# A change to a kernel

A Trainium2 kernel in raw Bass. Each change is traced through the code before it is run; then its result is given, and at the end why.

## The inputs

From the reference program:

~~~python
kernel_name = 'mk_prb_d1_jaxref_r4_2dd148'
~~~

The reference program's inputs, by name, type and shape:

~~~text
L0_attn_x: float32 [4, 1024, 256]
L0_attn_Wq: float32 [256, 256]
L0_attn_bq: float32 [256]
L0_attn_Wk: float32 [256, 256]
L0_attn_bk: float32 [256]
L0_attn_Wv: float32 [256, 256]
L0_attn_bv: float32 [256]
L0_attn_Wo: float32 [256, 256]
L0_attn_bo: float32 [256]
L0_ffn_router_w: float32 [16, 256]
L0_ffn_router_b: float32 [16]
L0_ffn_w1: float32 [1024, 256]
L0_ffn_b1: float32 [1024]
L0_ffn_w2: float32 [256, 1024]
L0_ffn_b2: float32 [256]
~~~

## The kernel

This version passes the check below. Parts that the changes do not touch are left out, as marked.

~~~python
from contextlib import ExitStack
import numpy as np
import concourse.bass as bass
from concourse import mybir
F32 = mybir.dt.float32
BF16 = mybir.dt.bfloat16
I32 = mybir.dt.int32
ALU = mybir.AluOpType
ACT = mybir.ActivationFunctionType
AX = mybir.AxisListType
P = 128
B, T, D = 4, 1024, 256
H, HD = 16, 16
F, NBLK, TOPK = 1024, 16, 4
NT = T // P
KB = D // P
FB = F // P
GH = 4
NG = H // GH
GROUPS = B * NG
HALF = 512
QTR = 256
VW = HD + 1
OW = 32
NTERM = 6
NPIECE = 3
KROWS = NTERM * HD
SROWS = KROWS + NPIECE
# ... lines 29 to 31 left out
LOWEST = -3e38
EPS = 1e-5
SCALE = 1.0 / float(HD) ** 0.5
# ... lines 35 to 40 left out
UNITS = [(c, j) for c in range(2) for j in range(NT) if j * P < (c + 1) * HALF]
NU = len(UNITS)
# ... lines 43 to 45 left out
BANKS, P_COLS, STACKS = 7, 2304, 3
MOST = 4
RUNS = ((0, 1, 2, 3), (4, 5, 6, 7), (8, 9, 10, 11))
AHEAD = NU * GH + 8
# ... lines 50 to 55 left out
def diagonal(c, j):
    return j * P >= c * HALF
def hid(b, q, *blocks):
    return [("hid", b, q, m) for m in blocks]
def ffn(b, *tiles):
    return [("ffn", b, t, part) for t in tiles for part in range(2)]
# ... lines 62 to 69 left out
COST = {"hid": 2 * 4 * QTR, "masked": 2 * 4 * QTR + QTR, "ffn": FB // 2 * 4 * D, "proj": KB * 4 * HALF, "v": KB * 4 * (D + NBLK),
        "xnT": 4 * 2 * P, "chosenT": NT * P, "out": 4 * 4 * D, "outl": 3 * 4 * D, "maxT": P, "bo": KB * 4 * D}
ON_S = ("xnT", "proj", "v", "hid")
# ... lines 73 to 79 left out
def group_work(b, g):
    more = b + 1 < B
    w = []
    if g == 0:
# ... lines 84 to 86 left out
        else:
            w += after(0, hid(b, 2, *range(FB)) + ffn(b, 4))
        if more:
            w += after(8 if b else 9, xnT_of(b + 1, 0, 1, 2, 3) + proj(b + 1, (0, 0), (0, 1)))
    elif g == 1:
        if more:
            w += after(0, proj(b + 1, (1, 0)))
        if b:
            w += after(2, ffn(b, 0))
        if more:
            w += after(3, proj(b + 1, (1, 1)))
        if b:
            w += after(4, ffn(b, 1) + hid(b, 1, *range(FB)) + ffn(b, 2))
        else:
            w += after(4, ffn(b, 5) + hid(b, 3, 0, 1, 2, 3, 4, 5))
        if more:
            w += after(9, proj(b + 1, (2, 0)))
    elif g == 2:
        if more:
            w += after(0, proj(b + 1, (2, 1)))
        if b:
            w += after(1, ffn(b, 3) + hid(b, 2, 0, 1))
# ... lines 109 to 112 left out
        if b:
            w += after(6, hid(b, 2, 2, 3, 4, 5, 6, 7) + ffn(b, 4, 5))
        else:
            w += after(7, ffn(b, 6))
    else:
        if more:
            w += after(0, values_of(b + 1, *range(NT)))
        if b:
            w += after(0, hid(b, 3, *range(FB)) + ffn(b, 6, 7))
            if not more:
                w += after(9, out_of(b, 0, 1))
        else:
            w += after(6, ffn(b, 7))
    return w
# ... lines 127 to 132 stand in the diff
        w = width(u % NU) // P
        first = min(range(len(owner) - w + 1), key=lambda i: (max(owner[i:i + w]), sum(owner[i:i + w])))
        if u >= 0:
            at.append(first * P)
            over.append(max(owner[first:first + w]))
        owner[first:first + w] = [u] * w
    return at, over
PROBS_AT, PROBS_OVER = regions()
READ = {"ffn": 810, "maxT": 500, "chosenT": 1500, "out": 1450, "outl": 800, "bo": 900,
# ... lines 142 to 148 stand in the diff
        "low": 5100, "xn": 1580, "bias": 5700}
CHAIN = ("sin", "cos", "add", "high", "rest", "mid", "low")
RELOAD = 60000
NORMALISED = {0: 1, 3: 2, 7: 3}
def arrange():
    order, bank, before = [], {}, {}
    clock, free, user, reader = 0, [0] * BANKS, [None] * BANKS, [None] * BANKS
    ready = {"scalar": 0, "vector": 0}
    maxima = [("max", n, j) for n in range(GROUPS) for j in range(NU * GH)]
    scored, maxed, summed, exps, begun = 0, 0, 0, {}, False
# ... lines 159 to 163 left out
    def pool_work(ready, *works):
        pool_todo.extend((ready, what) for what in works)
    def pump():
        nonlocal pool_free
        while pool_todo and pool_free <= clock:
            able = [todo for todo in pool_todo if todo[0] <= clock]
# ... lines 170 to 179 left out
    def engine_of(kind):
        return "scalar" if kind in ON_S or kind == "score" else "vector"
    def may_fill(kind):
        engine = engine_of(kind)
        held = sum(reader[i] == engine and free[i] > clock for i in range(BANKS))
        return min(free) <= clock and held < MOST
    def fill(what, columns):
        nonlocal clock
        at = min(range(BANKS), key=lambda i: free[i])
        clock = max(clock, free[at]) + columns
        if user[at] is not None:
            before[what] = user[at]
        bank[what], user[at], reader[at] = at, what, engine_of(what[0])
        return at
    def read(what, at, columns):
        engine = engine_of(what[0])
        ready[engine] = max(ready[engine], clock + LATE) + columns
        free[at] = ready[engine] + FREED
    def do_max():
        nonlocal maxed, wide
        what = maxima[maxed]
        i, c, w = MAXU[what[2] // GH]
        order.append(what)
        wide = w > P
        maxed += 1
        read(what, fill(what, w), 5 * w // 2 + (160 if i > 3 and c == 0 else 310))
        n, k = (maxed - 1) // (NU * GH), (maxed - 1) % (NU * GH) + 1
        if k in (4 * GH, NU * GH):
            pool_work(ready["vector"], ("split", n, 0 if k == 4 * GH else 1))
    def do_score(n, k, h):
        nonlocal scored, wide
# ... lines 211 to 218 stand in the diff
        return summed + sum(len(run) for run in RUNS if at in run)
    def do_norm():
        chore = next(chore for chore in chores if chore[2][0] == "norm")
        chores.remove(chore)
        chores.insert(0, (0, 0, chore[2]))
        do_chore()
    def do_run():
        nonlocal summed, clock
# ... lines 227 to 229 left out
        clock = max(clock, exps[stop * GH], values_free if summed % NU in (0, 4) else 0) + 500
        for u in range(summed, stop):
            order.append(("pv", u))
            clock += 4 * width(u % NU)
        summed = stop
        if stop % NU in (0, 4):
            chores.append((clock, scored + 8, ("norm", (stop - 1) // NU, 0 if stop % NU else 1)))
    def work_ready(what):
        return what[0] != "ffn" or what[1] == 0 or gated.get((what[1], what[2] // 2, 2 * what[3] + 1), clock + 1) <= clock
    def do_work(works):
        nonlocal clock, wide
        what = works.pop(0)
        while not work_ready(what):
            clock += 50
# ... lines 244 to 246 left out
        if what[0] == "ffn":
            at = fill(what[:3], COST["ffn"])
            free[at] = clock + 4000
# ... lines 250 to 252 left out
            while not work_ready(what):
                clock += 50
                pump()
            order.append(what)
            clock += COST["ffn"]
            read(what, at, READ["ffn"])
            wide = True
            return 2 * COST["ffn"]
        read(what, fill(what, cost(what)), READ[what[0]])
        if what[0] == "chosenT":
            gates[what[1]] = ready["vector"] + GATES
        elif what[0] == "hid" and what[1] and what[3] % 2:
            pool_work(max(ready["scalar"], gates.get(what[1], 0)), ("gate", what[1], what[2], what[3] // 2))
        if what[0] == "out" and what[1] + 1 < B and what[2] % 2:
            pool_work(ready["vector"] + RELOAD, ("bias", what[1] + 1, what[2] // 2))
        if what[0] == "proj" and what[3] == 1 and scored:
            chores.append((ready["scalar"] + FREED, scored + 8, ("turn",) + what[1:3]))
        elif what[0] == "v" and what[2] == NT - 1 and scored:
            chores.append((ready["scalar"] + FREED, scored + 5, ("route", what[1])))
            chores.append((ready["scalar"] + FREED, scored + 9, ("found", what[1])))
        return cost(what)
    def chore_ready():
        able = [chore for chore in chores if chore[0] <= clock]
        return able and (ready["vector"] <= clock or any(due <= scored for _, due, _ in able))
    def do_chore():
        nonlocal values_free
        able = [chore for chore in chores if chore[0] <= clock]
        late = [chore for chore in able if chore[1] <= scored]
        chore = (late or able)[0]
# ... lines 282 to 285 left out
        what = chore[2]
        order.append(what)
        ready["vector"] = max(ready["vector"], clock)
        if what[0] == "norm":
            values_free = ready["vector"] + CHORE["norm"] + FREED
        ready["vector"] += CHORE[what[0]]
        if what[0] == "turn":
            pool_work(ready["vector"], *((step,) + what[1:] for step in CHAIN))
        elif what[0] == "newton" and not any(chore[2] == what for chore in chores):
            pool_work(ready["vector"], *(("xn", what[1], t) for t in range(NT)))
    def turn_ready():
        return bool(to_turn) and split.get(to_turn[0], clock + 1) <= clock
    def do_turn():
        work = to_turn.pop(0)
        do_work([("maxT",) + work])
        placed[work] = ready["vector"] + PLACE
    def max_ready():
        return maxed < len(maxima) and maxed < scored + AHEAD and may_fill("max")
    def wide_max_ready():
        return max_ready() and MAXU[maxima[maxed][2] // GH][2] > P
    def score_ready(n, k):
        if k in (0, 4) and placed.get((n, k // 4), clock + 1) > clock:
            return False
        return may_fill("score")
# ... lines 310 to 313 left out
    pool_work(clock + 40000, *((step, 0, r) for r in (2, 3) for step in CHAIN[3:]))
    works = ffn(0, 0, 1) + hid(0, 1, *range(FB)) + ffn(0, 2, 3)
    while maxed < 16 or not score_ready(0, 0):
# ... lines 317 to 323 left out
        else:
            clock += 50
    for n in range(GROUPS):
        later = group_work(n // NG, n % NG)
        if n in NORMALISED:
            b = NORMALISED[n]
            steps = [("stats", b, t) for t in range(NT)] + [("variance", b), ("guess", b)] + [("newton", b)] * NEWTON
            chores.extend((clock, scored + 2 * j + 2, what) for j, what in enumerate(steps))
# ... lines 332 to 337 stand in the diff
                stop = run_end()
                share = total * (i + 1) / (NU * GH)
                run_ready = scored >= stop * GH
                due = n * NU + k >= stop + 1 or PROBS_OVER[n * NU + k] >= summed
                may_work = works and may_fill(works[0][0]) and work_ready(works[0])
                pump()
                if chore_ready():
                    do_chore()
                if turn_ready():
                    do_turn()
                elif run_ready and (due or exps[stop * GH] <= clock):
# ... lines 349 to 360 left out
                else:
                    clock += 50
        while works:
            do_work(works)
    for what in LAST:
        if what == "run":
            do_run()
        elif what == "norm":
            do_norm()
        else:
            do_work([what])
    pool.extend(what for _, what in pool_todo)
    return order, bank, before, pool
LAST = ["run", "norm"] + [("outl", t) for t in range(NT // 2, NT)]
ORDER, BANK, BEFORE, POOL_ORDER = arrange()
# ... lines 376 to 387 stand in the diff
        def sem(name):
            return ctx.enter_context(nc.semaphore(name))
        banks = ctx.enter_context(nc.psum_tensor("banks", [P, BANKS, HALF], F32))
        o_bank = ctx.enter_context(nc.psum_tensor("o_bank", [P, HALF], F32))
        x_sb = sb("x_sb", [P, NT, D])
        xnT = sb("xnT", [P, 2, KB, T])
        acc = sb("acc", [P, NT, D])
        wq_sb = sb("wq_sb", [P, KB, D])
# ... lines 396 to 400 left out
        bqk_sb = sb("bqk_sb", [P, 2, KB])
        bv_sb = sb("bv_sb", [P, KB])
        rb_sb = sb("rb_sb", [P, NBLK])
        bo_sb = sb("bo_sb", [P, D])
        b1_sb = sb("b1_sb", [P, FB])
        cos_sb = sb("cos_sb", [P, T])
        sin_sb = sb("sin_sb", [P, T])
        ident = sb("ident", [P, P])
# ... lines 409 to 414 stand in the diff
        k_st = sb("k_st", [P, STACKS, GH, T], BF16)
        v_sb = sb("v_sb", [P, 2, NT, H, VW])
        probs = sb("probs", [P, GH, P_COLS])
        hT = sb("hT", [P, FB, QTR])
        rope_sb = sb("rope_sb", [P, 2, 2, T])
        yT = rope_sb[:, 0]
        wo_last = x_sb[:, 0, :]
        sel = gates[0:NBLK, 1, 0:FB // 2, :].rearrange("p a (c m) -> p (a c) m", m=P)
        o_norm = sb("o_norm", [P, 2, HALF])
# ... lines 424 to 426 left out
        chosenT = sb("chosenT", [NBLK, T], BF16)
# ... lines 428 to 438 left out
        recip = sb("recip", [P, HALF // 32])
# ... lines 440 to 454 left out
        mask_in = sem("mask_in")
# ... lines 456 to 462 left out
        s_fill = sem("s_fill")
        s_out = sem("s_out")
        m_fill = sem("m_fill")
        m_out = sem("m_out")
# ... lines 467 to 478 left out
        stacked = [sem(f"stacked{i}") for i in range(STACKS)]
# ... lines 480 to 500 left out
        def _(sp):
            for u in range(NT // 2):
                t = slice(2 * u, 2 * u + 2)
                sp.dma_start(x_sb[:, t, :], x_rows[0][:, t, :]).then_inc((*x_pair_in, x_in)[u], 16)
                if u == 1:
                    sp.dma_start(ident[:], ident_c).then_inc(ident_in, 16)
# ... lines 507 to 510 left out
            sp.dma_start(cos_sb[:], cos_c).then_inc(rope_in, 16)
            sp.dma_start(sin_sb[:], sin_c).then_inc(rope_in, 16)
            sp.dma_start(wv_sb[:, :, 0:D], wvT.rearrange("(k p) n -> p k n", p=P)).then_inc(wv_in, 16)
            sp.dma_start(wv_sb[:, :, D:D + NBLK], rwT.rearrange("(k p) n -> p k n", p=P)).then_inc(wv_in, 16)
            sp.dma_start(rb_sb[:], rb.partition_broadcast(P)).then_inc(bias_in, 16)
            sp.dma_start(bo_sb[:], bo.partition_broadcast(P)).then_inc(bias_in, 16)
            sp.dma_start(b2_sb, b2.partition_broadcast(P)).then_inc(bias_in, 16)
            sp.dma_start(b1_sb[:], b1).then_inc(bias_in, 16)
            sp.dma_start(bv_sb[:], bv).then_inc(bias_in, 16)
# ... lines 520 to 525 stand in the diff
            def term_rows(b, r, t):
                return term_scratch[b % 2, r, :, :, t].rearrange("c d n -> (c d) n")
            def load_acc(b, h):
                if b:
                    sp.wait_ge(stored[h], b * 16)
                t = slice(h * NT // 2, (h + 1) * NT // 2)
                sp.dma_start(acc[:, t, :], x_rows[b][:, t, :]).then_inc(acc_in[h], 16)
            def load_x(b):
                sp.wait_ge(s_out, S_COUNT["xnT", b - 1, NT // 2 - 1])
                sp.dma_start(x_sb[:], x_rows[b]).then_inc(x_in, 16)
            def store_out(b, h):
                sp.wait_ge(m_out, M_COUNT["out", b, 2 * h + 1])
# ... lines 538 to 551 left out
            def load_first_stack():
                for qk, stack in enumerate((q_st, k_st)):
                    sp.wait_ge(first_out[qk], NTERM * 16)
                    heads = term_scratch[0, qk, 0:GH]
# ... lines 556 to 559 left out
                    for t in range(NTERM):
                        if (Q_PIECE, K_PIECE)[r % 2][t] == piece:
                            sp.dma_start(term_rows(b, r, t), pieces[:, r % 2, piece, :]).then_inc(
                                pieces_out[r // 2], 16)
            def load_stacks(n):
                if n >= GROUPS:
                    return
                b, g = n // NG, n % NG
# ... lines 568 to 574 stand in the diff
            def place_maxima(n, half):
                if n >= GROUPS:
                    return
                sp.wait_ge(m_out, M_COUNT["maxT", n, half])
                if n:
                    sp.wait_ge(max_rows[half], n * 16)
                sp.dma_start(max_scratch[half], max_pcT[:, half, :]).then_inc(max_out[half], 16)
                sp.wait_ge(max_out[half], (n + 1) * 16)
                sp.dma_start(q_st[KROWS:SROWS, n % STACKS, :, half * HALF:(half + 1) * HALF],
                             max_scratch[half].rearrange("(k c i) m -> k c (i m)", k=NPIECE, c=GH)).then_inc(
                                 max_rows[half], 16)
            def store_chosen(b):
                if b >= 3:
                    for buffer in range(2):
                        sp.wait_ge(gates_in[buffer], (b - 2) * 2 * 32)
                sp.wait_ge(m_out, M_COUNT["chosenT", b])
                sp.dma_start(gate_scratch[b % 2], chosenT[:]).then_inc(chosen_out, 16)
            def load_gates(b, q):
                if b == 1 and q == 1:
                    sp.wait_ge(s_out, S_COUNT["hid", 0, 3, FB - 1])
                elif b > 1 or q > 1:
                    sp.wait_ge(gated, (b * 4 + q - 5) * FB // 2)
                if q == 0:
                    sp.wait_ge(chosen_out, b * 16)
                tokens = slice(q * QTR, (q + 1) * QTR)
                for i in range(2):
                    rows = gate_scratch[b % 2].rearrange("(m i) t -> i m t", i=2)[i, :, tokens]
                    sp.dma_start(gates[i * 64:(i + 1) * 64, q % 2], rows.partition_broadcast(64)).then_inc(
                        gates_in[q % 2], 16)
            def store_y(n, c):
# ... lines 605 to 608 left out
                sp.dma_start(y_scratch[b % 2, n % NG, :, c * HALF:(c + 1) * HALF], o_norm[:, c, :]).then_inc(y_out[c], 16)
            def load_y(b, c, first, stop):
                sp.wait_ge(y_out[c], (b * NG + stop) * 16)
                sp.wait_ge(low_done, chain(min(b + 1, B - 1), 2))
                if b:
                    sp.wait_ge(m_fill, M_COUNT["out", b - 1, 3])
                at = first % 2 * GH * HD
                values = y_scratch[b % 2, first:stop, :, c * HALF:(c + 1) * HALF]
                values = values.rearrange("g (h v) q -> (g h) v q", h=GH)[:, 0:HD, :]
                sp.dma_start(yT[at:at + (stop - first) * GH * HD, first // 2, c * HALF:(c + 1) * HALF],
# ... lines 619 to 627 left out
            load_stacks(1)
            place_maxima(0, 0)
            store_pieces(0, 2)
            for b in range(B):
                n = b * NG
                more = b + 1 < B
                place_maxima(n, 1)
                if b == 0:
# ... lines 636 to 649 stand in the diff
                    load_acc(b, 1)
                if b + 2 < B:
                    load_x(b + 2)
                elif not more:
                    sp.wait_ge(s_out, S_COUNT["xnT", B - 1, NT // 2 - 1])
                    sp.dma_start(wo_last, wo_last_c).then_inc(wo_last_in, 16)
                place_maxima(n + 1, 1)
                if b:
                    load_gates(b, 2)
# ... lines 659 to 667 left out
                if b:
                    load_gates(b, 3)
# ... lines 670 to 690 left out
            for u in range(2, 4):
                sp.wait_ge(m_out, M_COUNT["outl", 2 * u + 1])
# ... lines 693 to 697 left out
        def _(pool):
            def rotate(step, b, r):
# ... lines 700 to 705 left out
                else:
                    pool.wait_ge(rotated, chain(b, r) * 2)
                    nc.gpsimd.tensor_tensor(y, y, y2, ALU.add).then_inc(roped, 1)
# ... lines 709 to 729 left out
            def gate(b, q, pair):
                pool.wait_ge(s_out, S_COUNT["hid", b, q, 2 * pair + 1])
# ... lines 732 to 741 left out
            def split_maxima(n, half):
                if n == 0 and half == 0:
                    pool.wait_ge(pad_set, 7)
                pool.wait_ge(m_out, M_COUNT["max", n, (NU if half else 4) * GH - 1])
                if n:
                    pool.wait_ge(m_out, M_COUNT["maxT", n - 1, half])
# ... lines 748 to 759 left out
            def add_biases(b, h):
                t = slice(h * NT // 2, (h + 1) * NT // 2)
                pool.wait_ge(acc_in[h], b * 16 + 16)
                nc.gpsimd.tensor_tensor(acc[:, t, :], acc[:, t, :], bo_sb[:, None, :].broadcast_to([P, NT // 2, D]),
                                        ALU.add).then_inc(acc_ready[h], 1)
# ... lines 765 to 772 left out
            nc.gpsimd.memset(k_st[KROWS:P, :, :, :], 1.0).then_inc(ones_set, 1)
            pool.wait_ge(ones_set, 2)
            pool.wait_ge(bias_in, 16 * 5)
            nc.gpsimd.tensor_copy(bv_wide, bv_sb[:, :, None].broadcast_to([P, KB, P])).then_inc(bv_spread, 1)
            pool.wait_ge(chosen_ready, 1)
            pool.wait_ge(m_out, M_COUNT["bo",])
            nc.gpsimd.tensor_tensor(bo_sb[:], bo_sb[:], b2_sb, ALU.add).then_inc(ones_set, 1)
# ... lines 780 to 800 left out
        def _(act):
            def filled(*what):
                act.wait_ge(s_fill, S_COUNT[what])
                return banks[:, BANK[what], :]
            def first_high_piece(r, c):
                half = slice(c * HALF, (c + 1) * HALF)
# ... lines 807 to 809 left out
            def first_mid_piece(r, c):
                half = slice(c * HALF, (c + 1) * HALF)
# ... lines 812 to 814 left out
            def take_xnT(b, u):
                t = slice(2 * u * P, 2 * (u + 1) * P)
                bank = filled("xnT", b, u)
                nc.scalar.activation(xnT[:, b % 2, :, t], bank.rearrange("p (k n) -> p k n", k=KB),
                                     ACT.Copy).then_inc(s_out, 1)
            def take_projection(b, r, c):
                mb, qk = r // 2, r % 2
                y, _ = rope_pair(r)
                bank = filled("proj", b, r, c)
# ... lines 824 to 828 left out
                nc.scalar.activation(y[:, c * HALF:(c + 1) * HALF], bank, ACT.Identity,
                                     bias=bqk_sb[:, qk, mb:mb + 1]).then_inc(s_out, 1)
            def take_v(b, t):
                bank = filled("v", b, t)
                nc.scalar.activation(v_sb[:, b % 2, t, :, 0:HD], bank[:, 0:D].rearrange("p (h d) -> p h d", h=H),
                                     ACT.Copy)
                nc.scalar.activation(raw_logits[:, t, :], bank[:, D:D + NBLK], ACT.Copy).then_inc(s_out, 1)
            def hidden(b, q, m):
                if m == 0 and (b or q):
                    act.wait_ge(m_fill, M_COUNT[("ffn", b, 2 * q - 1) if q else ("ffn", b - 1, NT - 1)])
                nc.scalar.activation(hT[:, m, :], filled("hid", b, q, m)[:, 0:QTR], ACT.Relu,
                                     bias=b1_sb[:, m:m + 1]).then_inc(s_out, 1)
            def exp(n, k, h):
                c, j = UNITS[k]
                w = (c + 1) * HALF - max(c * HALF, j * P)
# ... lines 844 to 851 stand in the diff
                elif what[0] == "proj":
                    take_projection(*what[1:])
                elif what[0] == "v":
                    take_v(*what[1:])
                elif what[0] == "hid":
                    hidden(*what[1:])
            act.wait_ge(pad_set, 1)
            nc.scalar.activation(warm[:, 1:2], warm[:, 0:1], ACT.Exp)
# ... lines 860 to 882 left out
            for what in STEPS:
                if what[0] == "score":
# ... lines 885 to 888 left out
        def _(pe):
            def free_bank(*what):
                if what in BEFORE:
                    if BEFORE[what] in S_COUNT:
                        pe.wait_ge(s_out, S_COUNT[BEFORE[what]])
                    else:
                        pe.wait_ge(m_out, M_COUNT[BEFORE[what]])
                return banks[:, BANK[what], :]
            def turn_x(b, u):
                pe.wait_ge(xn_ready, b * NT + 2 * u + 2)
                bank = free_bank("xnT", b, u)
                for k in range(KB):
                    for i in range(2):
                        at = (2 * k + i) * P
                        last = nc.tensor.transpose(bank[:, at:at + P], x_sb[:, 2 * u + i, k * P:(k + 1) * P], ident[:])
                last.then_inc(s_fill, 1)
            def project(b, r, c):
                mb, w = r // 2, (wq_sb, wk_sb)[r % 2]
                if r == 0:
                    pe.wait_ge(s_out, S_COUNT["xnT", b, 2 * c + 1])
                bank = free_bank("proj", b, r, c)
                for k in range(KB):
                    last = nc.tensor.matmul(bank, w[:, k, mb * P:(mb + 1) * P],
                                            xnT[:, b % 2, k, c * HALF:(c + 1) * HALF],
                                            start=(k == 0), stop=(k == KB - 1))
                last.then_inc(s_fill, 1)
            def values(b, t):
                bank = free_bank("v", b, t)
                for k in range(KB):
                    last = nc.tensor.matmul(bank[:, 0:D + NBLK], xnT[:, b % 2, k, t * P:(t + 1) * P], wv_sb[:, k, :],
                                            start=(k == 0), stop=(k == KB - 1))
                last.then_inc(s_fill, 1)
            def turn_chosen(b):
                pe.wait_ge(chosen_ready, b + 1)
                bank = free_bank("chosenT", b)
                for t in range(NT):
                    last = nc.tensor.transpose(bank.bitcast(BF16)[0:NBLK, t * P:(t + 1) * P], chosen[:, t, :], identb[:])
                last.then_inc(m_fill, 1)
            def hidden(b, q, m):
                bank = free_bank("hid", b, q, m)
                tokens = slice(q * QTR, (q + 1) * QTR)
                for k in range(KB):
                    last = nc.tensor.matmul(bank[:, 0:QTR], w1_sb[:, k, m * P:(m + 1) * P], xnT[:, b % 2, k, tokens],
                                            start=(k == 0), stop=(b > 0 and k == KB - 1))
                if b == 0:
                    if q == 0 and m == 0:
                        pe.wait_ge(m_out, M_COUNT["chosenT", 0])
                    last = nc.tensor.matmul(bank[:, 0:QTR], sel[:, m, :], chosenT[:, tokens], start=False, stop=True)
                last.then_inc(s_fill, 1)
            def ffn_tile(b, t, part):
                bank = free_bank("ffn", b, t) if part == 0 else banks[:, BANK["ffn", b, t], :]
                for m in range(part * FB // 2, (part + 1) * FB // 2):
                    if t % 2 == 0 and b == 0:
                        pe.wait_ge(s_out, S_COUNT["hid", b, t // 2, m])
                    elif t % 2 == 0 and m % 2 == 0:
                        pe.wait_ge(gated, (b * 4 + t // 2 - 4) * FB // 2 + m // 2 + 1)
                    last = nc.tensor.matmul(bank[:, 0:D], hT[:, m, t % 2 * P:(t % 2 + 1) * P], w2_sb[:, m, :],
                                            start=(m == 0), stop=(m == FB - 1))
                if part == 1:
                    last.then_inc(m_fill, 1)
            def max_unit(n, k, h):
                at = n % STACKS
                if k == 0 and h == 0:
                    pe.wait_ge(stacked[at], (n // STACKS + 1) * STACK_INC)
                i, c, w = MAXU[k]
                bank = free_bank("max", n, k * GH + h)
                nc.tensor.matmul(bank[:, 0:w], q_st[0:KROWS, at, h, i * P:(i + 1) * P],
                                 k_st[0:KROWS, at, h, c * HALF:c * HALF + w], start=True, stop=True).then_inc(m_fill, 1)
            def turn_maxima(n, half):
                pe.wait_ge(max_pcs, 2 * n + half + 1)
                bank = free_bank("maxT", n, half)
                nc.tensor.matmul(bank[:, 0:P], max_pc[:, half, :], identb[:], start=True, stop=True).then_inc(m_fill, 1)
            def biases():
# ... lines 962 to 964 left out
                for k in range(KB):
                    last = nc.tensor.matmul(bank[:, 0:D], bv_wide[:, k, :], wo_sb[:, k, :], start=(k == 0),
                                            stop=(k == KB - 1))
                last.then_inc(m_fill, 1)
            def out_tiles(b, u):
# ... lines 970 to 972 left out
                for i in range(2):
                    t = 2 * u + i
                    for k in range(KB):
                        last = nc.tensor.matmul(bank[:, i * D:(i + 1) * D], yT[:, k, t * P:(t + 1) * P],
                                                wo_sb[:, k, :], start=(k == 0), stop=(k == KB - 1))
                last.then_inc(m_fill, 1)
# ... lines 979 to 985 left out
            def last_out(t):
# ... lines 987 to 990 left out
                    pe.wait_ge(normed, 2 * GROUPS + i // 2)
                nc.tensor.matmul(banks[:, BANK["outl", t], 0:D], o_norm[:, 1, i * P:(i + 1) * P], wo_last, start=False,
                                 stop=True).then_inc(m_fill, 1)
            def score(n, k, h):
                c, j = UNITS[k]
                at = n % STACKS
                q0 = max(c * HALF, j * P)
                w = (c + 1) * HALF - q0
# ... lines 999 to 1015 stand in the diff
                    last = nc.tensor.matmul(o_bank[h * OW:h * OW + VW, q0:HALF], v_sb[:, b % 2, j, g * GH + h, :],
                                            probs[:, h, PROBS_AT[u]:PROBS_AT[u] + HALF - q0], start=(j == 0),
                                            stop=(j == 4 * c + 3), tile_position=(0, h * OW))
                last.then_inc(pv_done, 1)
            def work(what):
                if what[0] == "xnT":
                    turn_x(*what[1:])
                elif what[0] == "proj":
# ... lines 1024 to 1030 left out
                elif what[0] == "ffn":
# ... lines 1032 to 1037 left out
                    out_tiles(*what[1:])
            pe.wait_ge(pad_set, 2)
            for _ in range(WARM):
                nc.tensor.matmul(banks[:, BANKS - 1, :], pieces[:, 0, 0, 0:P], pieces[:, 0, 0, 0:HALF], start=True, stop=True)
            pe.wait_ge(ident_in, 16)
            for what in FIRST:
                if what == ("proj", 0, 0, 0):
                    pe.wait_ge(wqk_in, 32)
# ... lines 1046 to 1052 stand in the diff
            pe.wait_ge(ones_set, 2)
            for what in STEPS:
                if what == ("ffn", 0, 0, 0):
                    pe.wait_ge(w2_in, 16)
                if what == ("pv", 0):
                    pe.wait_ge(pad_set, 7)
                if what[0] == "score":
                    score(*what[1:])
# ... lines 1061 to 1071 left out
        def _(dve):
            ln_steps = [0]
            steps = [0]
            def filled(*what):
                dve.wait_ge(m_fill, M_COUNT[what])
                return banks[:, BANK[what], :]
# ... lines 1078 to 1093 left out
            def ln_variance(first, stop):
# ... lines 1095 to 1099 left out
                ln_link(nc.vector.tensor_scalar(var[:, first:stop], mv[:, first:stop, 1], EPS, None, ALU.add))
            def ln_guess(first, stop):
                t = slice(first, stop)
                ln_link(nc.vector.tensor_scalar(guess[:, t], var[:, t].bitcast(I32), 1, None, ALU.logical_shift_right))
                ln_link(nc.vector.tensor_scalar(rstd[:, t].bitcast(I32), guess[:, t], -1.0, RSQRT_MAGIC,
                                                ALU.mult, ALU.add))
            def ln_newton(first, stop):
# ... lines 1107 to 1109 left out
                ln_link(nc.vector.scalar_tensor_tensor(rstd[:, t], square[:, t], 1.5, rstd[:, t], ALU.add, ALU.mult))
# ... lines 1111 to 1118 left out
            def turn_halves(b, r):
# ... lines 1120 to 1122 left out
                dve.wait_ge(s_out, S_COUNT["proj", b, r, 1])
                nc.vector.stream_shuffle(y2, y, [p ^ (HD // 2) for p in range(32)]).then_inc(turned, 1)
            def first_rotation(r, c):
                half = slice(c * HALF, (c + 1) * HALF)
                y, y2 = (x[:, half] for x in rope_pair(r))
                dve.wait_ge(s_out, S_COUNT["proj", 0, r, c])
# ... lines 1129 to 1131 left out
                nc.vector.tensor_tensor(y, y, y2, ALU.add).then_inc(first_rope, 1)
            def first_remainder(r, c):
                half = slice(c * HALF, (c + 1) * HALF)
# ... lines 1135 to 1137 left out
            def first_low_piece(r, c):
                half = slice(c * HALF, (c + 1) * HALF)
# ... lines 1140 to 1143 left out
            def route_logits(b):
                dve.wait_ge(s_out, S_COUNT["v", b, NT - 1])
                link(nc.vector.tensor_tensor(logits[:, :, 0:NBLK], raw_logits[:],
                                             rb_sb[:, None, :].broadcast_to([P, NT, NBLK]), ALU.add))
                for t in range(NT):
                    last = nc.vector.max(top8[:, t, :], logits[:, t, 0:NBLK])
                link(last)
            def route_top(b):
                link(nc.vector.tensor_copy(top4[:, :, 0:TOPK], top8[:, :, 0:TOPK]))
                for t in range(NT):
                    last = nc.vector.match_replace(marked[:, t, :], top4[:, t, :], logits[:, t, :], -LOWEST)
                link(last)
                nc.vector.tensor_tensor(chosen[:], marked[:, :, 0:NBLK], logits[:, :, 0:NBLK],
                                        ALU.not_equal if b else ALU.is_equal).then_inc(chosen_ready, 1)
            def take_chosen(b):
                bank = filled("chosenT", b)
                if b == 1:
                    dve.wait_ge(s_out, S_COUNT["hid", 0, 3, FB - 1])
                elif b:
                    dve.wait_ge(chosen_out, (b - 1) * 16)
                nc.vector.tensor_copy(chosenT[:], bank.bitcast(BF16)[0:NBLK, :]).then_inc(m_out, 1)
            def max_unit(n, k, h):
                i, c, w = MAXU[k]
                half, at = i // 4, i % 4
                if c == 1:
                    dve.wait_ge(m_out, M_COUNT["max", n, (4 + at) * GH + h])
                bank = filled("max", n, k * GH + h)
                to = row_max[:, n % 2, half, h, at:at + 1]
                if half and c == 0:
                    ins = nc.vector.tensor_reduce(part_max[:, h, at:at + 1], bank[:, 0:w], AX.X, ALU.max)
                else:
                    least = part_max[:, h, at:at + 1] if half else LOWEST
# ... lines 1176 to 1181 stand in the diff
                    dve.wait_ge(max_out[half], n * 16)
                nc.vector.tensor_copy(max_pcT[:, half, :], bank[0:NPIECE * GH * 4, 0:P]).then_inc(m_out, 1)
            def add_ffn(b, t):
                bank = filled("ffn", b, t)
                dve.wait_ge(acc_ready[t // 4], b + 1)
                nc.vector.tensor_tensor(acc[:, t, :], acc[:, t, :], bank[:, 0:D], ALU.add).then_inc(m_out, 1)
            def take_biases():
                bank = filled("bo")
                nc.vector.tensor_tensor(bo_sb[:], bo_sb[:], bank[:, 0:D], ALU.add).then_inc(m_out, 1)
            def normalise(n, c):
                dve.wait_ge(pv_done, n * NU + (NU if c else 4))
# ... lines 1193 to 1197 left out
                link(nc.vector.tensor_tensor(heads[:, :, 0:HD], heads[:, :, 0:HD],
                                             recip[:, :, None].broadcast_to([P, HALF // OW, HD]), ALU.mult))
# ... lines 1200 to 1202 left out
            def normalise_last():
                n = GROUPS - 1
                dve.wait_ge(pv_done, GROUPS * NU)
# ... lines 1206 to 1209 left out
                for part in range(2):
                    q = slice(part * QTR // OW, (part + 1) * QTR // OW)
                    link(nc.vector.tensor_tensor(heads[:, q, 0:HD], heads[:, q, 0:HD],
                                                 recip[:, q, None].broadcast_to([P, QTR // OW, HD]), ALU.mult))
                    q = slice(part * QTR, (part + 1) * QTR)
                    nc.vector.transpose(o_norm[:, 1, q], o_bank[:, q]).then_inc(normed, 1)
            def add_last_out(t):
                bank = filled("outl", t)
                if t % 2 == 0:
                    dve.wait_ge(m_out, M_COUNT["ffn", B - 1, t + 1])
                nc.vector.tensor_tensor(acc[:, t, :], acc[:, t, :], bank[:, 0:D], ALU.add).then_inc(m_out, 1)
            def add_out(b, u):
                bank = filled("out", b, u)
                if u % 2 == 0:
                    dve.wait_ge(m_out, M_COUNT["ffn", b, 2 * u + 3])
                nc.vector.tensor_tensor(acc[:, 2 * u:2 * u + 2, :], acc[:, 2 * u:2 * u + 2, :],
                                        bank.rearrange("p (i n) -> p i n", i=2), ALU.add).then_inc(m_out, 1)
            def take(what):
                if what[0] == "chosenT":
                    take_chosen(*what[1:])
                elif what[0] == "ffn":
# ... lines 1231 to 1242 left out
            nc.vector.memset(pieces[:, 0, 0, 0:HALF], 1.0).then_inc(pad_set, 1)
# ... lines 1244 to 1263 left out
            first_remainder(1, 1)
            first_low_piece(1, 0)
            first_low_piece(1, 1)
            dve.wait_ge(pad_set, 7)
            dve.wait_ge(bias_in, 16 * 5)
            route_logits(0)
            route_top(0)
            take_biases()
# ... lines 1272 to 1281 stand in the diff
                    ln_variance(0, NT)
                elif what[0] == "guess":
                    ln_guess(0, NT)
                elif what[0] == "newton":
                    ln_newton(0, NT)
                elif what[0] == "turn":
                    turn_halves(*what[1:])
                elif what[0] == "route":
                    route_logits(*what[1:])
                elif what[0] == "found":
                    route_top(*what[1:])
                elif what[0] != "ffn" or what[3] == 1:
                    take(what[:3])
def constants():
    theta = np.power(np.float32(2500), (np.float32(-2.0) * np.arange(HD // 2, dtype=np.float32) / np.float32(HD)),
                     dtype=np.float32)
    angle = (np.arange(1, T + 1, dtype=np.float32)[:, None] * theta[None, :]).astype(np.float64)
    lane = np.arange(P) % (HD // 2)
    sign = np.where(np.arange(P) % HD < HD // 2, -1.0, 1.0)
    cos = np.cos(angle).T[lane].astype(np.float32)
    sin = (np.sin(angle).T[lane] * sign[:, None]).astype(np.float32)
    tri = np.zeros((P, HALF), np.float32)
    tri[:, HALF - P:] = np.where(np.arange(P)[None, :] > np.arange(P)[:, None], -BIG, 0.0)
    sel = np.zeros((NBLK, FB, P), np.float32)
    for m in range(FB):
        for i in range(P):
            sel[(m * P + i) // (F // NBLK), m, i] = -BIG
# ... lines 1309 to 1315 stand in the diff
    a = {k: np.asarray(v) for k, v in inputs.items()}
    arrays = {
        "x": a["L0_attn_x"].reshape(B * T, D),
        "wqT": a["L0_attn_Wq"].T, "bq": a["L0_attn_bq"].reshape(KB, P).T, "wkT": a["L0_attn_Wk"].T, "bk": a["L0_attn_bk"].reshape(KB, P).T,
        "wvT": a["L0_attn_Wv"].T, "bv": a["L0_attn_bv"].reshape(KB, P).T, "woT": a["L0_attn_Wo"].T, "bo": a["L0_attn_bo"],
        "rwT": a["L0_ffn_router_w"].T, "rb": a["L0_ffn_router_b"],
        "w1T": a["L0_ffn_w1"].T, "b1": a["L0_ffn_b1"].reshape(FB, P).T, "w2T": a["L0_ffn_w2"].T, "b2": a["L0_ffn_b2"],
    }
    arrays.update(constants())
    wo_last = np.zeros((GH, OW, D), np.float32)
    wo_last[:, :HD] = arrays["woT"][(H - GH) * HD:].reshape(GH, HD, D)
    arrays["wo_last"] = wo_last.reshape(P, D)
    arrays = {f"in_{k}": np.ascontiguousarray(v) for k, v in arrays.items()}
# ... lines 1329 to 1331 left out
    pieces = nc.dram_tensor("term_scratch", [2, 4, P // HD, HD, NTERM, T], BF16, kind="Internal").ap()
    values = nc.dram_tensor("y_scratch", [2, NG, P, T], F32, kind="Internal").ap()
    scratch = nc.dram_tensor("max_scratch", [2, NPIECE * GH * 4, P], BF16, kind="Internal").ap()
    chosen = nc.dram_tensor("gate_scratch", [2, NBLK, T], BF16, kind="Internal").ap()
    out = nc.dram_tensor("out", [B * T, D], F32, kind="ExternalOutput").ap()
    block_kernel(nc, *args, pieces, scratch, values, chosen, out)
    r = _run(nc, [arrays], core_ids=[0])
    return r.results[0]["out"].reshape(B, T, D)
~~~

## The check

Each version is built for the chip and then run in the instruction-level simulator with its race detector on. The run must end, and the outputs must be finite and agree with the reference within bounds. A version can fail by a data race, a semaphore race, a deadlock, NaN or inf, wrong values, a read of memory that it has not written, or a refusal by the build. The simulator fills memory that was never written with NaN and refuses most reads of bytes that still belong to an earlier tile. The race detector takes semaphore waits and drains, with what follows from them, as order. Queue order serves between TensorE's matmuls and transposes, except in the row-tile case below; on another engine it does not order a compute instruction's write after an earlier compute instruction's read, whatever the distance. It also counts as data races, when nothing orders them, two engines on one PSUM bank and 32-partition quadrant, reads included; two matmuls from different row tiles of one tiling mode into one bank and quadrant; and two Pool instructions in which different Q7 cores both read or both write the same 16 partitions, the cores being counted from each operand's start partition. A wait on an engine's compute instruction covers its earlier compute instructions. Most reads of SBUF or PSUM bytes last written under another tensor's name are refused, padding included.

## Change 1, to the kernel above

~~~diff
--- before.py
+++ after.py
@@ -127,6 +127,10 @@
 def width(k):
     c, j = UNITS[k]
     return (c + 1) * HALF - max(c * HALF, j * P)
+def shared(k):
+    return HALF // width(k)
+def masked_late(n, k):
+    return diagonal(*UNITS[k]) and (False)
 def regions():
     owner, at, over = [-4 * NU] * (P_COLS // P), [], []
     for u in range(-3 * NU, GROUPS * NU):
@@ -142,7 +146,7 @@
         "hid": 830, "xnT": 1140, "proj": 1380, "v": 830}
 CHORE = {"norm": 4900, "turn": 2900, "route": 3000, "found": 6000, "stats": 800, "variance": 1800, "guess": 1000,
          "newton": 1450}
-LATE, FREED = 460, 370
+LATE, FREED, HANDED = 460, 370, 420
 SPLIT, PLACE = 1200, 16000
 GATED, GATES = 500, 20000
 POOL = {"gate": 2700, "split": 3600, "sin": 5640, "cos": 5640, "add": 5640, "high": 2500, "rest": 5100, "mid": 2500,
@@ -211,8 +215,13 @@
         what = ("score", n, k, h)
         order.append(what)
         wide = not diagonal(*UNITS[k])
-        scored += 1
-        read(what, fill(what, width(k) + (P if diagonal(*UNITS[k]) else 0)), 11 * width(k) // 5 + 30)
+        scored += shared(k)
+        columns, late = shared(k) * width(k), masked_late(n, k)
+        at = fill(what, columns + (shared(k) * P if diagonal(*UNITS[k]) and not late else 0))
+        if late:
+            ready["vector"] = max(ready["vector"], clock + LATE) + 5 * shared(k) * P // 2 + 180
+            ready["scalar"] = max(ready["scalar"], ready["vector"] + HANDED - LATE)
+        read(what, at, 11 * columns // 5 + 30)
         exps[scored] = free[bank[what]]
     def run_end():
         at = summed % NU
@@ -332,6 +341,8 @@
         total, done = sum(cost(what) for what in works + [what for _, what in later]), 0
         for i in range(NU * GH):
             k, h = i // GH, i % GH
+            if h % shared(k):
+                continue
             while later and later[0][0] <= k:
                 works.append(later.pop(0)[1])
             while True:
@@ -376,12 +387,13 @@
 SPLITS = {what[1:]: i for i, what in enumerate(what for what in POOL_ORDER if what[0] == "split")}
 STEPS = ORDER[len(FIRST):]
 S_ORDER = [what for what in ORDER if what[0] in ON_S + ("score",)]
-M_ORDER = [what[:3] for what in ORDER if what[0] in READ and what[0] not in ON_S and (what[0] != "ffn" or what[3] == 1)
-           or what[0] == "max"]
+M_ORDER = [what if what[0] == "score" else what[:3] for what in ORDER
+           if what[0] in READ and what[0] not in ON_S and (what[0] != "ffn" or what[3] == 1) or what[0] == "max"
+           or what[0] == "score" and masked_late(*what[1:3])]
 S_COUNT = {what: n + 1 for n, what in enumerate(S_ORDER)}
 M_COUNT = {what: n + 1 for n, what in enumerate(M_ORDER)}
 def block_kernel(nc, x, wqT, bq, wkT, bk, wvT, bv, woT, bo, rwT, rb, w1T, b1, w2T, b2,
-                 cos_c, sin_c, ident_c, identb_c, tri_c, sel_c, wo_last_c, term_scratch, max_scratch, y_scratch, gate_scratch, out):
+                 cos_c, sin_c, ident_c, identb_c, tri_c, late_tri_c, sel_c, wo_last_c, term_scratch, max_scratch, y_scratch, gate_scratch, out):
     with ExitStack() as ctx:
         def sb(name, shape, dt=F32):
             return ctx.enter_context(nc.sbuf_tensor(name, shape, dt))
@@ -409,6 +421,7 @@
         identb = sb("identb", [P, P], BF16)
         tri = sb("tri", [P, HALF], BF16)
         tri_k = tri[:, HALF - P:HALF]
+        late_tri = sb("late_tri", [P, P], BF16)
         gates = sb("gates", [P, 2, FB, QTR], BF16)
         pieces = sb("pieces", [P, 2, NPIECE, T], BF16)
         q_st = sb("q_st", [P, STACKS, GH, T], BF16)
@@ -520,6 +533,7 @@
             sp.dma_start(identb[:], identb_c).then_inc(mask_in, 16)
             sp.dma_start(tri[:], tri_c).then_inc(mask_in, 16)
             sp.dma_start(sel, sel_c).then_inc(mask_in, 16)
+            sp.dma_start(late_tri[:], late_tri_c).then_inc(mask_in, 16)
             sp.dma_start(w1_sb[:], w1T.rearrange("(k p) n -> p k n", p=P)).then_inc(w1_in, 16)
             sp.dma_start(w2_sb[:], w2T.rearrange("(k p) n -> p k n", p=P)).then_inc(w2_in, 16)
             sp.dma_start(wo_sb[:], woT.rearrange("(k p) n -> p k n", p=P)).then_inc(wo_in, 16)
@@ -568,7 +582,7 @@
                 mb, at = g // 2, n % STACKS
                 sp.wait_ge(pieces_out[mb], (b + 1) * PIECES_INC)
                 if n >= STACKS:
-                    sp.wait_ge(s_out, S_COUNT["score", n - STACKS, NU - 1, GH - 1])
+                    sp.wait_ge(s_out, S_COUNT["score", n - STACKS, NU - 1, GH - shared(NU - 1)])
                 for qk, stack in enumerate((q_st, k_st)):
                     heads = term_scratch[b % 2, 2 * mb + qk, (g % 2) * GH:(g % 2 + 1) * GH]
                     sp.dma_start(stack[0:KROWS, at], heads.rearrange("c d t n -> (d t) c n")).then_inc(stacked[at], 16)
@@ -636,14 +650,14 @@
                     store_pieces(0, 3)
                 load_stacks(n + 2)
                 if b:
+                    store_chosen(b)
                     store_y(n - 1, 1)
                     load_y(b - 1, 1, 2, 4)
+                    load_gates(b, 0)
+                    load_gates(b, 1)
                 store_y(n, 0)
                 place_maxima(n + 1, 0)
                 if b:
-                    store_chosen(b)
-                    load_gates(b, 0)
-                    load_gates(b, 1)
                     store_out(b - 1, 0)
                     load_acc(b, 0)
                     store_out(b - 1, 1)
@@ -844,8 +858,11 @@
                 u = n * NU + k
                 if h == 0 and PROBS_OVER[u] >= 0:
                     act.wait_ge(pv_done, PROBS_OVER[u] + 1)
-                nc.scalar.activation(probs[:, h, PROBS_AT[u]:PROBS_AT[u] + w], filled("score", n, k, h)[:, 0:w],
-                                     ACT.Exp, scale=SCALE).then_inc(s_out, 1)
+                if masked_late(n, k):
+                    act.wait_ge(m_out, M_COUNT["score", n, k, h])
+                bank = filled("score", n, k, h)[:, 0:shared(k) * w].rearrange("p (h w) -> p h w", w=w)
+                nc.scalar.activation(probs[:, h:h + shared(k), PROBS_AT[u]:PROBS_AT[u] + w], bank, ACT.Exp,
+                                     scale=SCALE).then_inc(s_out, 1)
             def take(what):
                 if what[0] == "xnT":
                     take_xnT(*what[1:])
@@ -999,17 +1016,22 @@
                 if j == 0 and h == 0:
                     pe.wait_ge(max_rows[c], (n + 1) * 16)
                 bank = free_bank("score", n, k, h)
-                last = nc.tensor.matmul(bank[:, 0:w], k_st[0:SROWS, at, h, j * P:(j + 1) * P],
-                                        q_st[0:SROWS, at, h, q0:q0 + w], start=True, stop=not diagonal(c, j))
-                if diagonal(c, j):
-                    last = nc.tensor.matmul(bank[:, 0:P], tri_k, identb[:], start=False, stop=True)
+                bank = bank[:, 0:shared(k) * w].rearrange("p (h w) -> p h w", w=w)
+                mask = diagonal(c, j) and not masked_late(n, k)
+                for i in range(shared(k)):
+                    last = nc.tensor.matmul(bank[:, i], k_st[0:SROWS, at, h + i, j * P:(j + 1) * P],
+                                            q_st[0:SROWS, at, h + i, q0:q0 + w], start=(i == 0),
+                                            stop=i == shared(k) - 1 and not mask)
+                if mask:
+                    last = nc.tensor.matmul(bank[:, :, 0:P], tri_k, identb[:, None, :].broadcast_to([P, shared(k), P]),
+                                            start=False, stop=True)
                 last.then_inc(s_fill, 1)
             def pv(u):
                 n, k = u // NU, u % NU
                 b, g = n // NG, n % NG
                 c, j = UNITS[k]
                 q0 = max(c * HALF, j * P) - c * HALF
-                pe.wait_ge(s_out, S_COUNT["score", n, k, GH - 1])
+                pe.wait_ge(s_out, S_COUNT["score", n, k, GH - shared(k)])
                 if j == 0 and (n or c):
                     pe.wait_ge(normed, 2 * n + c)
                 for h in range(GH):
@@ -1046,7 +1068,7 @@
                 if what == ("v", 0, 0):
                     pe.wait_ge(wv_in, 32)
                 if what == ("chosenT", 0):
-                    pe.wait_ge(mask_in, 48)
+                    pe.wait_ge(mask_in, 64)
                 if what == ("hid", 0, 0, 0):
                     pe.wait_ge(w1_in, 16)
                 work(what)
@@ -1176,6 +1198,12 @@
                     ins = nc.vector.tensor_tensor_reduce(bank[:, 0:w], bank[:, 0:w], tri[:, HALF - w:HALF],
                                                          1.0, least, ALU.add, ALU.max, to)
                 ins.then_inc(m_out, 1)
+            def mask(n, k, h):
+                w = width(k)
+                dve.wait_ge(s_fill, S_COUNT["score", n, k, h])
+                bank = banks[:, BANK["score", n, k, h], 0:shared(k) * w].rearrange("p (h w) -> p h w", w=w)[:, :, 0:P]
+                nc.vector.tensor_tensor(bank, bank, late_tri[:, None, :].broadcast_to([P, shared(k), P]),
+                                        ALU.add).then_inc(m_out, 1)
             def copy_maxima(n, half):
                 bank = filled("maxT", n, half)
                 if n:
@@ -1272,10 +1300,13 @@
             take_chosen(0)
             turn_halves(0, 2)
             turn_halves(0, 3)
-            dve.wait_ge(mask_in, 48)
+            dve.wait_ge(mask_in, 64)
             for what in STEPS:
                 if what[0] == "max":
                     max_unit(what[1], what[2] // GH, what[2] % GH)
+                elif what[0] == "score":
+                    if masked_late(*what[1:3]):
+                        mask(*what[1:])
                 elif what[0] == "stats":
                     ln_stats(*what[1:])
                 elif what[0] == "variance":
@@ -1309,7 +1340,7 @@
     eye = np.eye(P, dtype=np.float32)
     bf = mybir.dt.np(BF16)
     return {"cos": cos, "sin": sin, "ident": eye, "identb": eye.astype(bf), "tri": tri.astype(bf),
-            "sel": sel.astype(bf)}
+            "late_tri": np.ascontiguousarray(tri[:, HALF - P:].T).astype(bf), "sel": sel.astype(bf)}
 def kernel(**inputs):
     import concourse.bacc as _bacc
     from concourse.bass_utils import run_bass_kernel_spmd as _run
~~~

### Trace

1. Hunks in order.
- `shared(k)`, `masked_late`: helper functions, the second always False.
- `HANDED`: a model constant.
- `do_score`: one order entry now covers `shared(k)` heads.
- Group loop: skips `h % shared(k)`.
- `M_ORDER` and the signature: possible score entries, `late_tri_c`.
- SBUF `late_tri` [128,128] bf16, with one more DMA on `mask_in`.
- `load_stacks`: waits on another score key.
- SP queue: `store_chosen` and `load_gates(b, 0..1)` move up.
- `exp`: one activation over several heads.
- `score`: several matmuls into one bank, one mask matmul.
- `pv`: waits on another key. `mask_in` waits go from 48 to 64.
- DVE: `mask` and a `score` branch. Constants: `late_tri`.

2. Unit shapes. `UNITS` has k=0..3 for c=0 and k=4..11 for c=1. Widths are 512, 384, 256, 128, then 512 five times, 384, 256, 128: k=4..8 are 512, k=9 is 384, k=10 is 256, k=11 is 128. So `shared` is 1 except k=2 and k=10 (2) and k=3 and k=11 (4). Scores exist for h=0,2 at k=2,10 and for h=0 at k=3,11. The sharing units are all diagonal.

3. Do all visible keys exist? `load_stacks` asks for (n-3, 11, 4-4=0), which exists. `pv` asks for h=3 when shared is 1, h=2 when 2, h=0 when 4; all exist and each is the last entry of its unit. `BEFORE` holds only issued entries. `exps[scored]` is written after `scored += shared(k)`; every unit sums to 4, so `exps[stop * GH]` is present once `scored >= stop * GH`. No KeyError follows from printed lines.

4. PSUM contents at k=3: w=128, `bank` viewed [P,4,128]. i=0 uses `start=True`: bits of the whole bank on all four quadrants are cleared and columns 0..127 written. i=1,2,3 use `start=False` on columns with clear bits, so they overwrite. The Trainium skill's PSUM page gives exactly this idiom: `first_mm` only on the first matmul in the bank, with later groups on disjoint columns. The mask matmul then finds all bits set and adds. At k=2: w=256, i=0 writes 0..255, i=1 writes 256..511, and the mask adds at 0..127 and 256..383. Right in both cases. For k=0, shared 1, the shape is [P,1,512], the same operation as before.

5. Mask operands. The stationary operand is `tri_k` [128,128] bf16; the moving one is `identb[:, None, :].broadcast_to([P, shared, P])` with at most 512 columns and a zero step, which is only a read. The output `bank[:, :, 0:P]` is within one bank and has the same free shape. The result per head is `tri_k` transposed, as before. PE writes of one group stay in queue order in one row tile. The operands look legal.

6. Activation. Output `probs[:, h:h+shared, at:at+w]` is [P,4,128] or [P,2,256], and the input view has the same shape. Wait: `filled("score", n, k, h)` covers the last matmul because `s_fill` is on `last`. The write over old probabilities: `if h == 0 and PROBS_OVER[u] >= 0` still runs, because h=0 always exists. It reads one bank and does not cross it. Bank reuse waits on `s_out` of that single entry, after the whole read.

7. Scheduler skips. The `continue` precedes the `later` pop, but h=0 is never skipped, so every k pops its work. The last trip is i=44, with share 45/48 of the work; `while works` drains the rest. Can `maxed < scored + AHEAD` now let row maxima be overwritten too soon? By that test, group n maxima need scored above 48(n-1)-8, so at least score (n-2,10) is out. That score comes after (n-2,4), which needs `placed` for half 1, hence DVE has already taken maxT(n-2,1). Pool's split read ended before it. This closes.

8. `M_ORDER` parses as A or B or (score and masked_late). The last term is False, so counts contain only max and reader entries. In DVE, `score` now enters its own branch and does nothing. `mask` never runs, so no DVE write to PSUM is added.

9. `mask_in`: identb, tri, sel, late_tri give 64. PE and DVE both wait 64, the full count. Any other wait on it stands in lines left out. `late_tri` has no reader. The parameter order tri, late_tri, sel agrees with the dictionary order, followed by `wo_last`.

10. Space: `late_tri` adds 256 bytes per partition. The printed tensors are large (q_st and k_st 49152, probs 36864, v_sb 17408, xnT 16384, rope 16384), but several tensors are left out, so no total can be formed. The kernel is fairly full; a small risk remains.

11. SP reorder, n=4, b=1. The new queue is: place_maxima(4,1), load_stacks(6), store_chosen(1), store_y(3,1), load_y(0,1,2,4), load_gates(1,0), load_gates(1,1), store_y(4,0), place_maxima(5,0). Can SP's wait for `M_COUNT["chosenT", 1]` close a cycle? Its removed neighbours now come later: store_y(3,1) feeds the o_norm half that normalise(4,1) rewrites; that norm follows pv of group 4's last unit, after its works are drained. place_maxima(5,0) is needed by score (5,0), also after the drain of group 4's works. Both lie after chosenT(1), provided it is a work of group 4.

12. load_y(0,1,2,4) feeds out(0,2) and out(0,3). If PE had either before chosenT(1), SP and PE would wait on each other. The placement stands in lines 84 to 86, left out. Printed lines show hid(b,0) must precede `after(2, ffn(b, 0))` in group 1, and gates need chosenT some 20000 clocks ahead, which puts it early. No cycle is shown.

13. load_gates waits. b=1, q=1 waits for hid(0,3,7), which belongs to batch 0 work and is also what take_chosen(1) waits for. b=2, q=0: gated >= 12; q=1: gated >= 16, the gates of batch 1 through q=3. hid(1,3) and ffn 6,7 are works of group 7, drained before group 8. Their gates come from load_gates(1,3), earlier in the SP queue. b=3: gates_in >= 64 per buffer, two batch-1 loads of 32 each, long issued. `load_gates(b,0)` waits `chosen_out` b*16, and its store is earlier. None depends on moved-down entries.

14. Data order after the move: gates buffers are still guarded by `gated`, gate_scratch by `gates_in` and `chosen_out`, chosenT by `chosen_out`. The move takes its waits with it, since they are inside the functions.

15. Weighing: no fault is found. The riskiest new access is the shared-bank matmul with `start=(i == 0)`, closed by the bit clearing of the first one and by `last.then_inc(s_fill, 1)`. The remaining doubts are a deadlock through out(b-1,2) against chosenT(b) in the left-out lines, and space. The forecast is a pass.

Verdict before the run: it passes the check (chance of passing: 84 in 100).

### Result

The version passed the check.

## Why change 1 passed

A near version deadlocked:

~~~text
DeadlockException: Deadlock detected!
simulate(): machine quiescent with 13 timeline(s) still parked — deadlock:
  Core 0: DVE waits for PE, PE waits for DVE.
  Core 0: DVE is stuck at I-9361 (CustomDveAnt, kernel.py:1198): m_fill (Sem125) is 105 and must be >= 106. PE I-4015 (Matmult, kernel.py:972) would add 1, but PE is stuck at it; 749 more instructions would add to it.
  Core 0: PE is stuck at I-4015 (Matmult, kernel.py:972): m_out (Sem126) is 105 and must be >= 106. DVE I-11900 (ISA, kernel.py:1198) would add 1, but comes 1 instruction after I-9361, where DVE is stuck; 845 more instructions would add to it.
[cut]
~~~

From that version to this one:

~~~diff
--- before.py
+++ after.py
@@ -131,5 +131,5 @@
     return HALF // width(k)
 def masked_late(n, k):
-    return diagonal(*UNITS[k]) and (width(k) <= QTR)
+    return diagonal(*UNITS[k]) and (False)
 def regions():
     owner, at, over = [-4 * NU] * (P_COLS // P), [], []
~~~

Every `M_COUNT` value serves two counters: PE, or another reader, waits on `m_out`, and DVE's `filled` waits on `m_fill`. Each `M_ORDER` entry must therefore raise both by one. Here `masked_late` ends in `(False)`, so the clause `what[0] == "score" and masked_late(*what[1:3])` adds nothing. Only the max and reader entries remain, the kinds whose fills raise `m_fill` and whose DVE reads raise `m_out`.

The near version has `(width(k) <= QTR)`. Its narrow diagonal scores enter `M_ORDER`, and `mask` adds 1 to `m_out`, yet `score` ends with `last.then_inc(s_fill, 1)` alone. From the first such score `m_fill` falls one behind `M_COUNT` per masked score, while `m_out` keeps up. DVE then waits for a later PE fill than its own. PE can supply it only while free banks last.

The message shows the end of that. DVE, likely in `max_unit`, needs `m_fill` 106 and has 105. The PE matmul that would add 1 itself waits for `m_out` 106, at 105. The rule comes from the code and the message.

The other new paths hold too: `start=(i == 0)` clears the bank's bits once, and later heads write disjoint columns, the idiom of the Trainium skill's PSUM page.

On a chip. No chip run of this version is shown, and a pass in the simulator leaves that open.

The trace in hindsight. The forecast was right. Step 8 decided it: with the last term False, "counts contain only max and reader entries". It did not ask whether a score would raise `m_fill`, and step 15 named the shared bank as the riskiest place instead of the count. Step 12 rested on left-out lines for where chosenT(1) stands relative to out(0,2); the pass settles that no cycle arises there. Step 10's open space total is settled by the build. Step 9 left other `mask_in` waits unseen; the run ended, so none blocked it.

To carry over. When a change lets a new kind of entry into an order list whose positions serve as wait values on a fill and a drain semaphore, check that the entry increments both; also read which entries the gating predicate really admits.
